# A change to a kernel

A Trainium2 kernel in raw Bass. Each change is traced through the code before it is run; then its result is given, and at the end why.

## The kernel

This version passes the check below. Parts that the changes do not touch are left out, as marked.

~~~python
import concourse.bass as bass
from concourse import mybir
from contextlib import ExitStack, contextmanager
import numpy as np
P=128
F32=mybir.dt.float32; F16=mybir.dt.float16; BF16=mybir.dt.bfloat16; U32=mybir.dt.uint32
ALU = mybir.AluOpType
ACT = mybir.ActivationFunctionType
X_AX=mybir.AxisListType.X
NB,T,D,NH=8,512,256,256
C=16
I=128; NE=16; NX=NE+1
HEADS,DH,PM=16,64,4
# ... lines 14 to 17 left out
RANK=8
# ... lines 19 to 26 left out
    return nc.Fori(0,n,engines=bass.OrderedEngineSet([eng.engine]),hint_back_edge=True)
# ... lines 28 to 41 left out
            def _(pool):
                nc.gpsimd.memset(ident[:,:],0.0).then_inc(s,1)
                pool.wait_ge(s,1)
                nc.gpsimd.affine_select(out=ident[:,:],in_=ident[:,:],compare_op=ALU.not_equal,fill=1.0,base=0,pattern=[[-1,P]],channel_multiplier=1).then_inc(s,1)
                pool.wait_ge(s,2)
def dense_stage(nc, XT, HT, x, xT, condT, wT_in, h0T, loads):
    with ExitStack() as ctx:
        sb=lambda n,s,d=F32: ctx.enter_context(nc.sbuf_tensor("mod_"+n,s,d))
        sem=ctx.enter_context(semaphores(nc,"mod_"))
        W=sb("W",[P,2,D]); xn=sb("xn",[P,2,2,2*D]); wy=sb("wy",[P,2,2,D]); sq=sb("sq",[P,2,D]); rt=sb("rt",[P,D]); dn=sb("dn",[P,D]); eps=sb("eps",[P,1]); ones=sb("ones",[P,P]); ysc=sb("ysc",[P,2,NB])
        ps_n=ctx.enter_context(nc.psum_tensor("mod_ps_n",[P,512],F32)); ps_d=ctx.enter_context(nc.psum_tensor("mod_ps_d",[P,2,2,512],F32))
        x_in=[sem(f"x_in{i}") for i in range(2)]; w_in,h_in,xt_in,rest_in,const,yscaled,modded,squared,summed,rooted,inverted,mixed,kept=[sem(n) for n in "w_in,h_in,xt_in,rest_in,const,yscaled,modded,squared,summed,rooted,inverted,mixed,kept".split(",")]
        block=ctx.enter_context(nc.Block())
        @block.sync
        def _(sp):
            ctx.enter_context(nc.allow_non_contiguous_dma(reason="a few small vectors"))
            sp.dma_start(h0T[:,:,:],condT).then_inc(h_in,16)
            sp.dma_start(W[:,:,:],wT_in.rearrange("(k p) o -> p k o",p=P)).then_inc(w_in,16)
            for b in range(NB):
                if b>=2: sp.wait_ge(mixed,b-1)
                sp.dma_start(xn[:,b%2],x[b].rearrange("(k i h) f -> i k (h f)",k=2,h=2)).then_inc(x_in[b%2],16)
            sp.dma_start(XT[:,:,:,:],xT).then_inc(xt_in,16)
            for dst,src in loads: sp.dma_start(dst,src).then_inc(rest_in,16)
            sp.wait_ge(xt_in,16); sp.wait_ge(rest_in,16*len(loads))
        @block.gpsimd
        def _(pool):
            nc.gpsimd.memset(ones[:,:],1.0).then_inc(const,1)
            nc.gpsimd.memset(eps[:,:],1e-8).then_inc(const,1)
# ... lines 70 to 87 left out
        def _(act):
            act.wait_ge(const,2)
            for b in range(NB):
                act.wait_ge(summed,b+1)
                if b: act.wait_ge(inverted,b)
                nc.scalar.activation(rt[:,:],ps_n[:,0:D],ACT.Sqrt,bias=eps[:,0:1]).then_inc(rooted,1)
        @block.tensor
        def _(pe):
            pe.wait_ge(const,2)
            for b in range(NB):
                pe.wait_ge(squared,b+1)
                if b: pe.wait_ge(rooted,b)
                for k in range(2): i=nc.tensor.matmul(ps_n[:,0:D],ones[:,:],sq[:,k],start=(k==0),stop=(k==1))
                i.then_inc(summed,1)
                pe.wait_ge(x_in[b%2],16*(b//2+1))
                if b>=2: pe.wait_ge(kept,b-1)
                for f in range(2):
                    for h in range(2):
                        for k in range(2): i=nc.tensor.matmul(ps_d[:,b%2,f,h*D:(h+1)*D],xn[:,b%2,k,h*D+f*P:h*D+(f+1)*P],wy[:,b%2,k],start=(k==0),stop=(k==1))
                i.then_inc(mixed,1)
def nystrom_stage(nc, HT, wqkv, out_w, out_b, conv, xg, ident, taps_dram):
    with ExitStack() as ctx:
        sb=lambda n,s,d=F32: ctx.enter_context(nc.sbuf_tensor("lm_"+n,s,d))
# ... lines 111 to 121 left out
            def _(pool):
                nc.gpsimd.memset(line[:,:],0.0).then_inc(zeroed,1)
                nc.gpsimd.memset(one[:,:],1.0).then_inc(const,1)
                nc.gpsimd.memset(qbd[:,:,:,:],0.0).then_inc(const,1)
                nc.gpsimd.memset(klbd[:,:,:],0.0).then_inc(const,1)
                nc.gpsimd.memset(bd[:,:],0.0).then_inc(const,1)
                nc.gpsimd.memset(A2b[:,:,:],0.0).then_inc(const,1)
                pool.wait_ge(const,5)
                for h in range(2): nc.gpsimd.memset(bd[h*DH:(h+1)*DH,h*DH:(h+1)*DH],1.0).then_inc(const,1)
            @block.sync
            def _(sp):
                sp.wait_ge(zeroed,1)
                sp.dma_start(line[:,P-1:P-1+TAPS],conv).then_inc(conv_in,16)
                sp.wait_ge(conv_in,16)
                sp.dma_start(taps_dram,line[:,:].rearrange("h (a l) -> h a l",a=1).broadcast_to([LH,P,P-1+WIN])).then_inc(line_out,16)
                sp.wait_ge(line_out,16)
                L=P-1+WIN
                sp.dma_start(taps[:,:,:],bass.AP(taps_dram.tensor,P-1,[[L-1,P],[P*L,LH],[1,WIN]])).then_inc(taps_in,16)
                sp.wait_ge(taps_in,16)
# ... lines 141 to 324 left out
            def _(act):
                for it in range(PINV):
                    act.wait_ge(st,2+5*it+5)
                    nc.scalar.activation(f(zt),ps[2][:,:],ACT.Copy,scale=0.25).then_inc(ac,1)
                act.wait_ge(st,2+5*PINV+2)
                nc.scalar.activation(o[:,:,:],po[:,:,:],ACT.Copy).then_inc(ac,1)
def adjacency_stage(nc, XT, HT, xg, rows_in, cols_in, vals_in, wq_w, wk_w, wv_w, wv_b, cols_dram):
    I32=mybir.dt.int32
    with ExitStack() as ctx:
        sb=lambda n,s,d=F32: ctx.enter_context(nc.sbuf_tensor("adj_"+n,s,d))
        sem=ctx.enter_context(semaphores(nc,"adj_"))
        ones=sb("ones",[P,P]); alpha=sb("alpha",[P,T]); wv=sb("wv",[P,2,D]); bv=sb("bv",[P,2])
# ... lines 337 to 473 left out
        value,xled,sigd,squared,diffed,moved,mixed,doubled,enced=[sem(n) for n in "value,xled,sigd,squared,diffed,moved,mixed,doubled,enced".split(",")]
        xl=sb("xl",[P,2,2,T]); sg=sb("sg",[P,2,2,T]); en=sb("en",[P,2,2,T]); df=sb("df",[P,2,2,T])
        ps_v=ctx.enter_context(nc.psum_tensor("adj_v",[P,2,2,512],F32))
        block=ctx.enter_context(nc.Block())
        @block.tensor
        def _(pe):
            with pe.Fori(0,NB//2) as it:
                for s in range(2):
                    b=it*2+s
                    pe.wait_ge(xled,b-1) if s else pe.wait_ge(xled,it*2)
                    for o in range(2):
                        for k in range(2): i=nc.tensor.matmul(ps_v[:,s,o,:],wv[:,k,o*P:(o+1)*P],HT[:,k,bass.ds(b,1),:].rearrange("p a t -> p (a t)"),start=(k==0),stop=(k==1))
                    i.then_inc(value,1)
# ... lines 487 to 502 left out
        def _(act):
            with act.Fori(0,NB//2) as it:
                for s in range(2):
                    b=it*2+s
                    act.wait_ge(xled,b+1)
                    act.wait_ge(moved,b-1) if s else act.wait_ge(moved,it*2)
                    nc.scalar.activation(sg[:,s],xl[:,s],ACT.Sigmoid,scale=-1.0).then_inc(sigd,1)
                    act.wait_ge(sigd,b+1)
                    nc.scalar.activation(sg[:,s],sg[:,s],ACT.Square).then_inc(squared,1)
# ... lines 512 to 527 left out
def lstm_stage(nc, XT, HT, wx, wh, bias, h0T, g, W2, ident, T=T):
    with ExitStack() as ctx:
        sb=lambda n,s,d=F32: ctx.enter_context(nc.sbuf_tensor(n,s,d))
        sem=ctx.enter_context(semaphores(nc,"lstm_"))
# ... lines 532 to 542 left out
        ones=sb("ones_rows",[P,C//2*NB],F16)
# ... lines 544 to 552 left out
        hT,b2,wT,wR=[g[n] for n in ("hT","b2","wT","wR")]
        w2_in=sem("w2_in"); generated=sem("generated"); sp_passed=sem("sp_passed"); biased=sem("biased"); rows=sem("rows"); w_hi=sem("w_hi")
        block=ctx.enter_context(nc.Block())
# ... lines 556 to 560 left out
        def _(sp):
            with loop(nc,sp,NIT) as it:
                sp.wait_ge(generated,it+1)
                sp.sem_inc(sp_passed,1)
                for k in range(2):
                    piece=W2[k*P:(k+1)*P,:].rearrange("p (a n) -> p a n",n=PIECE)[:,bass.ds((it>>1).with_bounds(min_val=0,max_val=7),1),:].rearrange("p a n -> p (a n)")
                    sp.dma_start(w2[:,k,bass.ds(RANK//2-(it&1)*(RANK//2),PIECE)],piece).then_inc(w2_in,16)
# ... lines 568 to 698 left out
def attention_core(nc, XT, HT, c_):
    NP_,BPI,PM,rope=c_.pairs,c_.batch_per_turn,c_.pm,c_.rope
    W_=NP_*P
    S=NP_*BPI
    QT=T//P
# ... lines 704 to 721 left out
    with ExitStack() as ctx:
        sb=lambda n,s,d=F32: ctx.enter_context(nc.sbuf_tensor(c_.name+"_"+n,s,d))
        sem=ctx.enter_context(semaphores(nc,c_.name+"_"))
# ... lines 725 to 738 left out
        h_hi,h_ready,cleared,proj,evac,turned,summed,hi,lo,pm_kept=[sem(n) for n in "h_hi,h_ready,cleared,proj,evac,turned,summed,hi,lo,pm_kept".split(",")]
        v_done,v_hi,v_low,tail_done,tail_kept,tail_low=[sem(n) for n in "v_done,v_hi,v_low,tail_done,tail_kept,tail_low".split(",")]
        s_done,maxed,m_step,m_ready,m_turned,m_copied=[sem(n) for n in "s_done,maxed,m_step,m_ready,m_turned,m_copied".split(",")]
        st_done,exped,p_low,pv_done,inverted,o_ready,o_turned,o_kept=[sem(n) for n in "st_done,exped,p_low,pv_done,inverted,o_ready,o_turned,o_kept".split(",")]
        o_done=[sem(f"o_done{m}") for m in range(2)]; added=[sem(f"added{m}") for m in range(2)]
        pe_passed=sem("pe_passed")
        def sliced(X,k,it): return X[:,k,bass.ds(it,1),:].rearrange("p a t -> p (a t)")
        block=ctx.enter_context(nc.Block())
# ... lines 747 to 898 left out
        def _(dve):
# ... lines 900 to 907 left out
            def rotate(it,j):
                n,what=divmod(j,2)
                if rope:
                    if j: dve.wait_ge(summed,it*2*S+j)
# ... lines 912 to 914 left out
                else:
                    if j>1: dve.wait_ge(lo,it*2*S+j-1)
                    dve.wait_ge(proj,it*2*S+j+1)
                    nc.vector.tensor_scalar(rot_of(j),pj[:,:],c_.bias(batch(it,n),what,n%NP_),c_.gate(batch(it,n),n%NP_),ALU.add,ALU.mult).then_inc(evac,1)
# ... lines 919 to 926 left out
            def split_max(it,n):
# ... lines 928 to 936 left out
                nc.vector.scalar_tensor_tensor(out=lo_,in0=mx[:,:,0:4],scalar=-1.0,in1=hi_,op0=ALU.mult,op1=ALU.subtract).then_inc(m_ready,1)
# ... lines 938 to 945 left out
            def low_values(it,n):
                dve.wait_ge(v_hi,it*S+n+1)
                nc.vector.tensor_tensor(V[:,n%4,0:QT,1,:,0:DH],vo[:,:].rearrange("p (t h d) -> p t h d",t=QT,h=2),V[:,n%4,0:QT,0,:,0:DH],ALU.subtract).then_inc(v_low,1)
            def normalise(it,n):
                dve.wait_ge(pv_done,it*S*QT+n*QT+QT)
                if n: dve.wait_ge(o_turned,it*S+n)
                sums=acc[:,:,0:QT*(DH+1)].rearrange("p h (a d) -> p h a d",a=QT)
                nc.vector.reciprocal(inv[:,:,:],sums[:,:,:,DH]).then_inc(inverted,1)
                dve.wait_ge(inverted,it*S+n+1)
                nc.vector.tensor_tensor(o32[:,:,:,:].rearrange("p a h d -> p h a d"),sums[:,:,:,0:DH],inv[:,:,:].rearrange("p h (a o) -> p h a o",o=1).broadcast_to([P,2,QT,DH]),ALU.mult).then_inc(o_ready,1)
            def add_outputs(it,n,m):
                b=it*BPI+n//NP_; src=(pj,vo)[m]
                dve.wait_ge(o_done[m],b+1)
                if rope: nc.vector.tensor_tensor(sliced(XT,m,b),sliced(XT,m,b),src[:,:],ALU.add).then_inc(added[m],1)
                else: nc.vector.scalar_tensor_tensor(out=sliced(XT,m,b),in0=src[:,:],scalar=c_.bo[:,m:m+1],in1=sliced(XT,m,b),op0=ALU.add,op1=ALU.add).then_inc(added[m],1)
# ... lines 961 to 989 left out
        def _(act):
            act.wait_ge(cleared,6)
            def high(it,j):
                n,what=divmod(j,2)
                if what and rope: nc.scalar.activation(QK[:,n%4,1,:,0:PM],c_.pmk[:,n%NP_],ACT.Copy).then_inc(pm_kept,1)
                act.wait_ge(summed if rope else evac,it*2*S+j+1)
                dst=QK[:,n%4,1,0,PM:PM+T] if what else QK[:,n%4,0,0,0:T]
                nc.scalar.activation(dst,rot_of(j),ACT.Copy).then_inc(hi,1)
            def keep_max(it,n):
                act.wait_ge(m_turned,it*S+n+1)
                nc.scalar.activation(mT[:,:],mtp[:,0:T],ACT.Copy).then_inc(m_copied,1)
# ... lines 1001 to 1012 left out
            def high_values(it,n):
                act.wait_ge(v_done,it*S+n+1)
                nc.scalar.activation(V[:,n%4,0:QT,0,:,0:DH],vo[:,:].rearrange("p (t h d) -> p t h d",t=QT,h=2),ACT.Copy).then_inc(v_hi,1)
            def keep_tail(it,n):
# ... lines 1017 to 1019 left out
                nc.scalar.activation(tail[:,:,:],by_head(st_ps[0:PM,0,T-P:T]),ACT.Copy).then_inc(tail_kept,1)
            def keep_outputs(it,n):
                act.wait_ge(o_turned,it*S+n+1)
                if rope: nc.scalar.activation(ao[:,n%NP_,:],vo[:,:],ACT.Copy).then_inc(o_kept,1)
                else: nc.scalar.activation(ao[:,n%NP_,:],vo[:,:],ACT.Identity,scale=c_.gate(batch(it,n),n%NP_),bias=c_.gated_bias(batch(it,n),n%NP_)).then_inc(o_kept,1)
            def high_tokens(it,n):
                if n>=NP_*HB: act.wait_ge(v_done,it*S+(n//NP_-HB+1)*NP_)
                if rope and n>=NP_*HB: act.wait_ge(tail_done,it*S+(n//NP_-HB+1)*NP_)
                for k in range(2):
                    nc.scalar.activation(h_of(n)[:,0,k,PM:PM+T],sliced(HT,k,batch(it,n)),ACT.Copy).then_inc(h_hi,1)
# ... lines 1030 to 1057 left out
        def _(pool):
# ... lines 1059 to 1061 left out
            def sum_up(it,j):
                if j: pool.wait_ge(lo,it*2*S+j)
                pool.wait_ge(turned,it*2*S+j+1)
                nc.gpsimd.tensor_tensor(rot_of(j),ab[:,0],ab[:,1],ALU.add).then_inc(summed,1)
            def low(it,j):
# ... lines 1067 to 1069 left out
                nc.gpsimd.tensor_tensor(dst[:,1],rot_of(j),dst[:,0],ALU.subtract).then_inc(lo,1)
            def split_tail(it,n):
                pool.wait_ge(tail_kept,it*S+n+1)
                v=V[0:PM,n%4,QT,:,:,0:DH]
                nc.gpsimd.tensor_tensor(v[:,1],tail[:,:,:],v[:,0],ALU.subtract).then_inc(tail_low,1)
            def low_tokens(it,n):
                for k in range(2):
                    pool.wait_ge(h_hi,2*(it*BPI+n//NP_)+k+1)
                    nc.gpsimd.tensor_tensor(h_of(n)[:,1,k,PM:PM+T],sliced(HT,k,batch(it,n)),h_of(n)[:,0,k,PM:PM+T],ALU.subtract).then_inc(h_ready,1)
# ... lines 1079 to 1095 left out
def attention_stage(nc, XT, HT, w_qkvT, w_outT, pmT, pmV, rope, ident):
    with ExitStack() as ctx:
        sb=lambda n,s,d=F32: ctx.enter_context(nc.sbuf_tensor("att_"+n,s,d))
        sem=ctx.enter_context(semaphores(nc,"att_"))
        w=sb("w",[P,2,2,3*INNER_],F16)
        wo=sb("wo",[P,PAIRS,D]); tab=sb("rope",[P,2,T]); pmk=sb("pmk",[P,PAIRS,2,PM],F16); pmv=sb("pmv",[PM,PAIRS,2,P],F16)
        after=sb("after",[P,P],BF16); ones=sb("ones",[P,P],BF16); identb=sb("identb",[P,P],BF16); identh=sb("identh",[PM,P],F16)
        with ExitStack() as c1:
# ... lines 1104 to 1109 left out
            def _(sp):
                for c in range(NCH):
                    if c>=2: sp.wait_ge(lo,c-1)
                    sp.dma_start(st[:,c%2],w_qkvT[:,c*512:(c+1)*512].rearrange("(k p) n -> p k n",p=P)).then_inc(ld[c%2],16)
                    if c==0: sp.dma_start(pk32[:,:,:],pmT).then_inc(ldk,16)
                    if c==1:
                        sp.dma_start(wo[:,:,:],w_outT.rearrange("(a p) n -> p a n",p=P)).then_inc(ld2,16)
                        sp.dma_start(tab[:,:,:],rope).then_inc(ld2,16)
                        sp.dma_start(pv32[:,:,:],pmV.rearrange("m n h d -> m n (h d)")).then_inc(ldk,16)
                sp.wait_ge(ld2,32)
            @block.scalar
            def _(act):
                for c in range(NCH):
                    act.wait_ge(ld[c%2],16*(c//2+1))
                    nc.scalar.activation(w[:,0,:,c*512:(c+1)*512],st[:,c%2],ACT.Copy).then_inc(hi,1)
            @block.vector
            def _(dve):
                nc.vector.tensor_copy(identb[:,:],ident[:,:]).then_inc(pmh,1)
                nc.vector.tensor_copy(identh[:,:],ident[0:PM,:]).then_inc(pmh,1)
                dve.wait_ge(ldk,32)
                nc.vector.tensor_copy(pmk[:,:,0],pk32[:,:,:]).then_inc(pmh,1)
                nc.vector.tensor_copy(pmv[:,:,0],pv32[:,:,:]).then_inc(pmh,1)
                dve.wait_ge(pmh,4)
                nc.vector.tensor_tensor(pmk[:,:,1],pk32[:,:,:],pmk[:,:,0],ALU.subtract).then_inc(pmh,1)
                nc.vector.tensor_tensor(pmv[:,:,1],pv32[:,:,:],pmv[:,:,0],ALU.subtract).then_inc(pmh,1)
                for c in range(NCH):
                    dve.wait_ge(hi,c+1)
                    nc.vector.tensor_tensor(w[:,1,:,c*512:(c+1)*512],st[:,c%2],w[:,0,:,c*512:(c+1)*512],ALU.subtract).then_inc(lo,1)
            @block.gpsimd
            def _(pool):
                n=[0]
                def step(i):
                    n[0]+=1; i.then_inc(g,1); pool.wait_ge(g,n[0])
                step(nc.gpsimd.memset(after[:,:],0.0))
                step(nc.gpsimd.affine_select(out=after[:,:],in_=after[:,:],compare_op=ALU.is_ge,fill=MASKED,base=0,pattern=[[-1,P]],channel_multiplier=1))
                step(nc.gpsimd.memset(ones[:,:],1.0))
        c=Core(); c.pairs=PAIRS; c.rope=True; c.pm=PM; c.w=w; c.wo=wo; c.tab=tab; c.pmk=pmk; c.pmv=pmv; c.after=after; c.ones=ones; c.identb=identb; c.identh=identh; c.ident=ident; c.name='att'
        c.batch_per_turn=BPI_ATT; c.h_buffers=BPI_ATT; c.w_of=lambda n: w
        attention_core(nc,XT,HT,c)
# ... lines 1149 to 1155 left out
def ffn0_stage(nc, XT, HT, Wq,bq,Wk,bk,Wv,bv,Wr,br,Wo,bo, ident, g_dram, i_dram):
    with ExitStack() as ctx:
        sb=lambda n,s,d=F32: ctx.enter_context(nc.sbuf_tensor("sel_"+n,s,d))
        I32=mybir.dt.int32
        NP0=K0//2
        gate=sb("gate",[P,NB,NP0]); idx=sb("idx",[1,NB*K0],I32); bias=sb("bias",[P,NB,3,NP0]); wo=sb("wo",[P,NP0,D]); bo_s=sb("bo",[P,2])
        identb=sb("identb",[P,P],BF16); ones=sb("ones",[P,P],BF16); gated_bias=sb("gated_bias",[P,NB,NP0])
        with ExitStack() as c1:
            sb1=lambda n,s,d=F32: c1.enter_context(nc.sbuf_tensor("pick_"+n,s,d))
            sem=c1.enter_context(semaphores(nc,"pick_"))
            wr=sb1("wr",[P,2,H0]); brs=sb1("br",[1,H0]); one=sb1("one",[1,NB]); hm=sb1("hm",[P,2,NB]); lg=sb1("lg",[NB,H0]); heads_i=sb1("heads_i",[P,NB*K0,H0],I32); heads=sb1("heads",[P,NB*K0,H0]); idb=sb1("idb",[P,NB*K0],I32); idf=sb1("idf",[P,NB*K0]); is_head=sb1("is_head",[P,NB*K0,H0]); term=sb1("term",[P,3,NB*K0,H0]); bt=sb1("bt",[P,3,H0]); sc=sb1("sc",[NB,8]); dist=sb1("dist",[NB,H0]); top=sb1("top",[NB,8]); ti=sb1("ti",[NB,8],U32); e4=sb1("e4",[NB,K0]); g=sb1("g",[NB,K0])
            pl=c1.enter_context(nc.psum_tensor("pick_l",[P,512],F32))
            ld,ldb,ids,mean,lgd,dv,ex,den,wr_out,picked,bl,e0s,all_biases,spread=[sem(n) for n in "ld,ldb,ids,mean,lgd,dv,ex,den,wr_out,picked,bl,e0s,all_biases,spread".split(",")]
# ... lines 1169 to 1190 left out
            def _(pool):
                nc.gpsimd.memset(one[:,:],1.0).then_inc(ids,1)
                nc.gpsimd.memset(ones[:,:],1.0).then_inc(ids,1)
                nc.gpsimd.iota(heads_i[:,:,:],pattern=[[0,NB*K0],[1,H0]],base=0,channel_multiplier=0).then_inc(ids,1)
            @block.tensor
            def _(pe):
                pe.wait_ge(ld,32); pe.wait_ge(ids,1); pe.wait_ge(mean,2)
                for k in range(2): nc.tensor.matmul(pl[0:NB,0:H0],hm[:,k,:],wr[:,k,:],start=(k==0),stop=False)
                nc.tensor.matmul(pl[0:NB,0:H0],one[:,:],brs[:,:],start=False,stop=True).then_inc(lgd,1)
            @block.scalar
            def _(act):
                act.wait_ge(dv,4)
                nc.scalar.activation(dist[:,:],lg[:,:],ACT.Exp,bias=sc[:,0:1],accum_out=sc[:,1:2]).then_inc(ex,1)
                act.wait_ge(dv,9)
                nc.scalar.activation(e4[:,:],top[:,0:K0],ACT.Exp,bias=sc[:,2:3],accum_out=sc[:,3:4]).then_inc(ex,1)
                nc.scalar.activation(sc[:,4:5],sc[:,2:3],ACT.Exp).then_inc(ex,1)
            @block.vector
            def _(dve):
# ... lines 1209 to 1212 left out
                nc.vector.tensor_reduce(out=hm[:,:,:],in_=HT[:,:,:,:],axis=mybir.AxisListType.X,op=ALU.add).then_inc(mean,1)
# ... lines 1214 to 1217 left out
                step(nc.vector.reduce_max(sc[:,5:6],lg[:,:],axis=mybir.AxisListType.X))
                step(nc.vector.tensor_scalar(sc[:,0:1],sc[:,5:6],-1.0,None,ALU.mult))
                dve.wait_ge(ex,1)
                step(nc.vector.reciprocal(sc[:,6:7],sc[:,1:2]))
# ... lines 1222 to 1227 left out
                step(nc.vector.reciprocal(sc[:,6:7],sc[:,7:8]))
# ... lines 1229 to 1235 left out
                for q in range(3):
                    for h in range(2):
                        r=slice(h*DH,(h+1)*DH)
                        i=nc.vector.tensor_reduce(out=bias[r,:,q,:],in_=term[r,q].rearrange("p (b n h) e -> p b n h e",n=NP0,h=2)[:,:,:,h],axis=mybir.AxisListType.X,op=ALU.add)
                step(i)
                dve.wait_ge(bl,32)
                step(nc.vector.tensor_tensor(gated_bias[:,:,:],bias[:,:,2,:],gate[:,:,:],ALU.mult))
        w=sb("w",[P,2,2,2,3*K0*DH],F16); wst=sb("wst",[P,2,3*K0*DH])
        c=Core(); c.pairs=NP0; c.rope=False; c.pm=0; c.w=w; c.wo=wo; c.ones=ones; c.identb=identb; c.ident=ident; c.name='picked'
        c.bo=bo_s
        c.batch_per_turn=2; c.h_buffers=2; c.w_of=lambda n: w[:,(n//NP0)%2]
        c.bias=lambda b,what,n: bias[:,bass.ds(b,1),what,n]
        c.gate=lambda b,n: gate[:,bass.ds(b,1),n]
        c.gated_bias=lambda b,n: gated_bias[:,bass.ds(b,1),n]
        sel=ctx.enter_context(semaphores(nc,"sel_")); w_loaded=sel("w_loaded"); w_hi=sel("w_hi"); c.w_ready=sel("w_ready")
        def select(nc,block,ctx_,hi):
            @block.sync
            def _(sp):
                with sp.Fori(0,NB+2) as it:
                    sp.wait_ge(c.w_ready,it)
                    for kk in range(K0):
                        r=sp.value_load(idx[0:1,bass.ds((it%NB)*K0+kk,1)],min_val=0,max_val=H0-1)
                        for q,src in enumerate((Wq,Wk,Wv)):
                            at=q*K0*DH+kk*DH
                            sp.dma_start(wst[:,:,at:at+DH],src[:,bass.ds(r*DH,DH)].rearrange("(k p) n -> p k n",p=P)).then_inc(w_loaded,16)
        c.select=select
        def high_weights(act,b,n):
            act.wait_ge(w_loaded,(b+1)*16*3*K0)
            nc.scalar.activation(c.w_of(n)[:,0],wst[:,:,:],ACT.Copy).then_inc(w_hi,1)
        def low_weights(pool,b,n):
            pool.wait_ge(w_hi,b+1)
            nc.gpsimd.tensor_tensor(c.w_of(n)[:,1],wst[:,:,:],c.w_of(n)[:,0],ALU.subtract).then_inc(c.w_ready,1)
        c.high_weights=high_weights; c.low_weights=low_weights
        attention_core(nc,XT,HT,c)
def cond1_stage(nc, XT, HT, g):
    BR=NB*RANK
    with ExitStack() as ctx:
# ... lines 1273 to 1345 stand in the diff
    return wall[:,part,x,at:at+n] if isinstance(x,int) else wall[:,part,bass.ds(x,1),at:at+n].rearrange("p a n -> p (a n)")
def rnn_dispatch_stage(nc, XT, HT, Wx, Wh, bias, h0T, gate_w, gate_b, swg, swu, swd, ewg, ewu, ewd, ident, wall, tile_row, last_row, group_experts, pad, pad_row, rows_dram):
    with ExitStack() as ctx:
        sb=lambda n,s,d=F32: ctx.enter_context(nc.sbuf_tensor("rnn_"+n,s,d))
        sem=ctx.enter_context(semaphores(nc,"rnn_"))
        NHALF=T//C; NL=NHALF//2-1; W=C//2*NB; I32=mybir.dt.int32
        NT=NB*T//P; REGION=NB*T+P; FULL=2*NT; ROW=D+2; SPARE=2*NB*T; JUNK=NE*(NB*T+2*P)
        banks=ctx.enter_context(nc.psum_tensor("rnn_banks",[P,2,2,512],F32))
        ps=lambda n: ctx.enter_context(nc.psum_tensor("rnn_"+n,[P,512],F32))
        pl=ps("logits"); pr=ps("rows"); pu=ps("up"); pc=ps("count")
        pa=pr[:,D:2*D]
        wx=sb("wx",[P,2,D]); wh=sb("wh",[P,2,D]); b=sb("b",[1,D])
        xs=sb("xs",[P,2,2,2,2,C//2,NB],F16)
        xf=sb("xf",[P,2,2,C//2,NB]); zeros=sb("zeros",[P,C//2,NB])
        wxp=sb("wxp",[P,2,2,D],F16); whp=sb("whp",[P,2,2,D],F16); bp=sb("bp",[P,D],F16); bhi=sb("bhi",[1,D],F16)
        hp=sb("hp",[P,2,2,NB],F16); hist=sb("hist",[P,2,2,NB,C]); ones=sb("ones",[P,W],F16)
        gw=sb("gw",[P,2,NE]); gb=sb("gb",[P,NE]); ones_f=sb("ones_f",[P,P]); before=sb("before",[P,P],BF16); all_ones=sb("all_ones",[P,P],BF16)
        wst=sb("wst",[P,2,3*D]); hs=sb("hs",[P,2,2,P],F16); gbr=sb("gbr",[P,NE]); lg=sb("lg",[P,NE]); xc=sb("xc",[P,2,P]); sgu=sb("sgu",[P,P]); t1=sb("t1",[P,P]); tg=sb("tg",[P,P]); hid=sb("hid",[P,2,P],F16)
        sv=sb("sv",[P,NE]); top=sb("top",[P,8]); topi=sb("topi",[P,8],U32); topf=sb("topf",[P,2]); tot=sb("tot",[P,1]); oh=sb("oh",[P,2,NE]); picked=sb("picked",[P,NE],BF16)
        gate=sb("gate",[P,2,2]); dest=sb("dest",[P,2,2]); dest_i=sb("dest_i",[P,2],I32); expert_i=sb("expert_i",[P,NE],I32); expert=sb("expert",[P,NE]); start=sb("start",[P,NE]); slot=sb("slot",[P,NE])
        slot_of=sb("slot_of",[P,2]); row_i=sb("row_i",[P,2],I32); row_of=sb("row_of",[P,2,2],U32); xrow=sb("xrow",[P,2,ROW],I32); pad_i=sb("pad_i",[P,2,NE],I32); lane_i=sb("lane_i",[P,1],I32); lane=sb("lane",[P,1])
        count_i=sb("count_i",[P,NT],I32); limits=sb("limits",[P,NT]); has=sb("has",[P,NE,NT],BF16); tau=sb("tau",[P,NE]); digit_i=sb("digit_i",[P,FULL//4],I32); digit_f=sb("digit_f",[P,FULL//4]); digits=sb("digits",[P,FULL//4]); one_digit=sb("one_digit",[P,FULL//4])
        first_row=sb("first_row",[P,NE]); held=sb("held",[P,NE]); full=sb("full",[P,NE]); upto=sb("upto",[P,NE]); unit=sb("unit",[P,NE]); te=sb("te",[P,1]); tk=sb("tk",[P,1]); last_e=sb("last_e",[P,1])
        loaded=sem("loaded"); init=sem("init"); zeroed=sem("zeroed"); wsplit=sem("wsplit"); h0split=sem("h0split")
        x_fp32=sem("x_fp32"); x_hi=sem("x_hi"); x_staged=sem("x_staged"); x_projected=sem("x_projected")
        pre_ready=sem("pre_ready"); hi_ready=sem("hi_ready"); h_fp32=sem("h_fp32"); h_ready=sem("h_ready")
        gate_loaded=sem("gate_loaded"); w_loaded=[sem(f"w_loaded{i}") for i in range(2)]; w_hi=sem("w_hi"); w_lo=sem("w_lo"); spare_sent=sem("spare_sent"); pads_made=sem("pads_made")
        hs_hi=sem("hs_hi"); hs_lo=sem("hs_lo"); logits=sem("logits"); bias_made=sem("bias_made"); listed=sem("listed"); packed=sem("packed"); bias_kept=sem("bias_kept"); biased=sem("biased"); x_added=sem("x_added"); sig=sem("sig"); row_turned=sem("row_turned"); row_hi=sem("row_hi"); row_lo=sem("row_lo"); chosen=sem("chosen"); counts=sem("counts")
        up_done=sem("up_done"); up_sig=sem("up_sig"); product=sem("product"); hid_hi=sem("hid_hi"); hid_lo=sem("hid_lo"); acc_done=sem("acc_done"); kept=sem("kept")
        tagged=[sem(f"tagged{c}") for c in range(2)]; sent=[sem(f"sent{c}") for c in range(2)]; dv=sem("dv"); first_rows=sem("first_rows"); dve_passed=sem("dve_passed"); pool_passed=sem("pool_passed")
        def pre(st,par): return banks[:,st,par,0:2*W].rearrange("p (u s b) -> p u s b",u=2,b=NB)
        def h_tile(k,sp): return hist[:,k,sp].rearrange("p b s -> p (b s)")
        base=HT[:,:,:,:].rearrange("p k b t -> p (k b t)").rearrange("p (j d) -> p j d",d=D)
        block=ctx.enter_context(nc.Block())
        @block.sync
        def _(sp):
            def load_expert(buf,g,u,d):
                for q,w in ((0,g),(2*I,u)): sp.dma_start(wst[:,buf,q:q+2*I].rearrange("p (k i) -> p k i",k=2),w.rearrange("(k p) i -> p k i",p=P)).then_inc(w_loaded[buf],16)
# ... lines 1384 to 1386 left out
            sp.dma_start(b[0:1,:],bias.rearrange("(a n) -> a n",a=1)).then_inc(loaded,16)
# ... lines 1388 to 1394 left out
            with loop(nc,sp,NL) as it:
                sp.wait_ge(w_lo,3*it+6)
                one=[w[bass.ds(it,1)].rearrange("e a c -> (e a) c") for w in (ewg,ewu,ewd)]
                load_expert(0,*one)
        @block.gpsimd
        def _(pool):
            nc.gpsimd.memset(ones[:,:],1.0).then_inc(init,1)
# ... lines 1402 to 1407 left out
            def stage(st,half,done):
                n=0
                for par in range(2):
                    for k in range(2):
                        src=XT[:,k,:,:].rearrange("p b (s q) -> p q s b",q=2)[:,par]
                        n+=1
                        nc.gpsimd.tensor_copy(xf[:,k,par], src[:,bass.ds(half,C//2),:]).then_inc(x_fp32,1)
                        pool.wait_ge(x_fp32, done+n)
                        nc.gpsimd.tensor_tensor(xs[:,st,0,k,par], xf[:,k,par], zeros[:,:,:], ALU.add).then_inc(x_hi,1)
                        pool.wait_ge(x_hi, done+n)
                        nc.gpsimd.tensor_tensor(xs[:,st,1,k,par], xf[:,k,par], xs[:,st,0,k,par], ALU.subtract).then_inc(x_staged,1)
# ... lines 1419 to 1435 left out
            def scatter(buf,c):
                nc.gpsimd.indirect_dma_start(rows_dram[:,:],bass.IndirectOffsetOnAxis(row_of[:,buf,c:c+1],0),xrow[:,buf,:],None).then_inc(sent[c],16)
            def add_state(tile,buf):
# ... lines 1439 to 1441 left out
                for k in range(2):
                    src=XT[:,k,:,at:at+C] if isinstance(tile,int) else XT[:,k,:,bass.ds(at,C)]
# ... lines 1444 to 1472 left out
        def _(pe):
            def project(st,n):
                par,u,c=n//14,n//7%2,n%7
                out=pre(st,par)[:,u]
                if c==0: return nc.tensor.matmul(out, bp[:,u*P:u*P+P], ones[:,:], start=(u==0),stop=False,skip_group_check=True)
                k,(wpart,xpart)=(c-1)//3,((0,0),(1,0),(0,1))[(c-1)%3]
                return nc.tensor.matmul(out, wxp[:,wpart,k,u*P:u*P+P], xs[:,st,xpart,k,par], start=False,stop=False,skip_group_check=True)
# ... lines 1480 to 1484 left out
            def downward(n):
                wpart,xpart=((0,0),(1,0),(0,1))[n]
                return nc.tensor.matmul(pa,hid[:,xpart],expert_weights(wall,wpart,NE,"down",0),start=False,stop=(n==2),skip_group_check=True)
# ... lines 1488 to 1536 left out
            pe.wait_ge(w_hi,3); pe.wait_ge(w_lo,3); pe.wait_ge(bias_kept,1)
# ... lines 1538 to 1551 left out
        def _(act):
            def high_weights(buf,x,q):
                dst=wall[:,0,x,q*D:(q+1)*D] if isinstance(x,int) else wall[:,0,bass.ds(x,1),q*D:(q+1)*D].rearrange("p a n -> p (a n)")
                nc.scalar.activation(dst,wst[:,buf,q*D:(q+1)*D],ACT.Copy).then_inc(w_hi,1)
            def tile_work(cs,tile,sp):
                if cs==0:
                    act.wait_ge(h_fp32,tile*C+C)
                    nc.scalar.activation(hs[:,0],hist[:,:,sp].rearrange("p k b s -> p k (b s)"),ACT.Copy).then_inc(hs_hi,1)
# ... lines 1560 to 1562 left out
                if cs==4:
                    act.wait_ge(row_turned,tile+1)
                    act.wait_ge(sent[1],16*tile+16)
                    nc.scalar.activation(xrow[:,sp,:].bitcast(F16)[:,0:D],pr[:,0:D],ACT.Copy).then_inc(row_hi,1)
# ... lines 1567 to 1569 left out
                if cs==11:
                    act.wait_ge(product,tile+1)
                    nc.scalar.activation(hid[:,0],tg[:,:],ACT.Copy).then_inc(hid_hi,1)
                if cs==15:
                    act.wait_ge(acc_done,tile+1)
                    to=base[:,tile] if isinstance(tile,int) else base[:,bass.ds(tile,1)].rearrange("p a d -> p (a d)")
                    nc.scalar.activation(to,pa,ACT.Copy).then_inc(kept,1)
# ... lines 1577 to 1605 left out
        def _(dve):
# ... lines 1607 to 1611 left out
            def low_weights(buf,x,q,count):
                dve.wait_ge(w_hi,count)
                dst=[wall[:,part,x,q*D:(q+1)*D] if isinstance(x,int) else wall[:,part,bass.ds(x,1),q*D:(q+1)*D].rearrange("p a n -> p (a n)") for part in range(2)]
                nc.vector.tensor_tensor(dst[1],wst[:,buf,q*D:(q+1)*D],dst[0],ALU.subtract).then_inc(w_lo,1)
# ... lines 1616 to 1618 left out
            def tile_work(cs,tile,sp):
                if cs==0: at[0],n[0]=tile*PER+setup,0
                if cs==1:
                    dve.wait_ge(hs_hi,tile+1)
                    nc.vector.tensor_tensor(hs[:,1],hist[:,:,sp].rearrange("p k b s -> p k (b s)"),hs[:,0],ALU.subtract).then_inc(hs_lo,1)
# ... lines 1624 to 1637 left out
                if cs==6:
                    dve.wait_ge(row_hi,tile+1)
                    words=xrow[:,sp,:].bitcast(F16)
                    nc.vector.tensor_tensor(words[:,D:2*D],pr[:,0:D],words[:,0:D],ALU.subtract).then_inc(row_lo,1)
# ... lines 1642 to 1660 left out
                if cs==12:
                    dve.wait_ge(hid_hi,tile+1)
                    nc.vector.tensor_tensor(hid[:,1],tg[:,:],hid[:,0],ALU.subtract).then_inc(hid_lo,1)
# ... lines 1664 to 1671 left out
            def step(half,cs,st):
                dve.wait_ge(h_fp32, half*C+cs+1)
                nc.vector.tensor_tensor(hp[:,:,1], hist[:,:,st,:,cs], hp[:,:,0], ALU.subtract).then_inc(h_ready,1)
            dve.wait_ge(loaded,48)
            for m,(src,dst) in enumerate(((wx[:,:,:],wxp),(wh[:,:,:],whp))):
# ... lines 1677 to 1679 left out
                nc.vector.tensor_tensor(lo,src,hi,ALU.subtract).then_inc(wsplit,1)
# ... lines 1681 to 1684 left out
            nc.vector.tensor_tensor(bp[32:33,:],b[0:1,:],bhi[0:1,:],ALU.subtract).then_inc(wsplit,1)
            for k in range(2):
                nc.vector.tensor_copy(hp[:,k,0],h0T[:,k]).then_inc(h0split,1)
                dve.wait_ge(h0split,2*k+1)
                nc.vector.tensor_tensor(hp[:,k,1],h0T[:,k],hp[:,k,0],ALU.subtract).then_inc(h0split,1)
# ... lines 1690 to 1745 left out
def expert_stage(nc, XT, HT, ident, wall, tile_row, last_row, group_experts, pad, pad_row, rows_dram, found_dram, out):
# ... lines 1747 to 1749 left out
    with ExitStack() as c2:
# ... lines 1751 to 1759 left out
        idh=sem2("identh"); loaded=[sem2(f"loaded{i}") for i in range(XB)]; turned=sem2("turned"); xt_kept=[sem2(f"turned_kept{i}") for i in range(2)]; up_done=sem2("up_done"); silu=sem2("silu"); product=sem2("product"); hi=sem2("hi"); lo=sem2("lo"); down=sem2("down"); y_kept=[sem2(f"y_kept{i}") for i in range(2)]; scattered=[sem2(f"scattered{i}") for i in range(YB)]
        pads_sent=sem2("pads_sent"); back=[sem2(f"back{i}") for i in range(2)]; paired=sem2("paired"); summed=sem2("summed"); stored=[sem2(f"stored{i}") for i in range(2)]
        block=c2.enter_context(nc.Block())
# ... lines 1763 to 1785 left out
        def _(pool):
            for e in range(NE):
                nc.gpsimd.indirect_dma_start(rows_dram[:,:],bass.IndirectOffsetOnAxis(pad_row[:,e:e+1],0),pad[:,e,:],None).then_inc(pads_sent,16)
            for g in range(NG):
                for i in range(G):
                    if i%2==0: pool.wait_ge(y_kept[i//2],g+1)
                    nc.gpsimd.indirect_dma_start(found_dram[:,:],bass.IndirectOffsetOnAxis(words(g,U32)[:,i,D:D+1],0),yt[:,g%YB,i],None).then_inc(scattered[g%YB],16)
# ... lines 1793 to 1825 left out
                        last=nc.tensor.matmul(pd[i//2][:,i%2],hid[:,g%2,xpart,i*P:(i+1)*P],expert_weights(wall,wpart,e,"down",0),start=(n==0 and i%2==0),stop=(n==2),skip_group_check=True)
# ... lines 1827 to 1884 left out
def prepare_stage(nc, wx, wh, bias, g, early, ident):
    with ExitStack() as ctx:
        sem1=ctx.enter_context(semaphores(nc,"gen_"))
        sq=ctx.enter_context(nc.sbuf_tensor("gen_sq",[NB,D],F32)); st=ctx.enter_context(nc.sbuf_tensor("gen_stats",[NB,5],F32)); cT=ctx.enter_context(nc.sbuf_tensor("gen_cT",[P,2,NB],F32))
        ps_c=ctx.enter_context(nc.psum_tensor("gen_ps_c",[P,512],F32)); ps_h=ctx.enter_context(nc.psum_tensor("gen_ps_h",[P,512],F32))
        const=sem1("const"); dv=sem1("dv"); root=sem1("root"); turned=sem1("turned"); hid=sem1("hid"); gel=sem1("gel"); doubled=sem1("doubled"); early_in=sem1("early_in"); weights_in=sem1("weights_in")
        c,w1,b1,ga,be,hT,ones,eps,mask=[g[n] for n in "c,w1,b1,gamma,beta,hT,ones,eps,mask".split(",")]
        block=ctx.enter_context(nc.Block())
        @block.sync
        def _(sp):
            ctx.enter_context(nc.allow_non_contiguous_dma(reason="a few small vectors"))
            for n,(to,given) in enumerate(early): sp.dma_start(to,given).then_inc(early_in if n<5 else weights_in,16)
        @block.gpsimd
        def _(pool):
            nc.gpsimd.memset(ones[:,:],1.0).then_inc(const,1)
            nc.gpsimd.memset(eps[:,:],float(np.finfo(np.float32).eps)).then_inc(const,1)
            nc.gpsimd.memset(st[:,4:5],1e-5).then_inc(const,1)
            nc.gpsimd.memset(mask[:,:],1.0).then_inc(const,1)
            pool.wait_ge(const,4)
            nc.gpsimd.affine_select(out=mask[:,:],in_=mask[:,:],compare_op=ALU.is_ge,fill=0.0,base=0,pattern=[[-RANK,NB]],channel_multiplier=1).then_inc(const,1)
            pool.wait_ge(const,5)
            nc.gpsimd.affine_select(out=mask[:,:],in_=mask[:,:],compare_op=ALU.is_ge,fill=0.0,base=RANK-1,pattern=[[RANK,NB]],channel_multiplier=-1).then_inc(const,1)
            pool.wait_ge(const,6)
# ... lines 1908 to 1928 left out
        def _(act):
            act.wait_ge(dv,5); act.wait_ge(const,3)
            nc.scalar.activation(st[:,2:3],st[:,1:2],ACT.Sqrt,scale=1.0/D,bias=st[:,4:5]).then_inc(root,1)
            act.wait_ge(hid,1)
            for k in range(2): i=nc.scalar.activation(hT[:,k],ps_h[:,k*NB:(k+1)*NB],ACT.Gelu,bias=b1[:,k:k+1])
            i.then_inc(gel,1)
            act.wait_ge(gel,1)
        @block.tensor
        def _(pe):
            pe.wait_ge(dv,7)
            for k in range(2): i=nc.tensor.transpose(ps_c[:,k*NB:(k+1)*NB],c[:,k*P:(k+1)*P],ident[0:NB,0:NB])
            i.then_inc(turned,1)
            pe.wait_ge(dv,9)
            for o in range(2):
                for k in range(2): i=nc.tensor.matmul(ps_h[:,o*NB:(o+1)*NB],w1[:,k,o*P:(o+1)*P],cT[:,k],start=(k==0),stop=(k==1))
            i.then_inc(hid,1)
def build(nc, a, out):
    with ExitStack() as ctx:
        sb=lambda n,s,d=F32: ctx.enter_context(nc.sbuf_tensor(n,s,d))
        XT=sb("XT",[P,2,NB,T]); HT=sb("HT",[P,2,NB,T]); ident=sb("ident",[P,P]); h0T=sb("h0T",[P,2,NB])
# ... lines 1949 to 1962 left out
        for n,shape in (("up",[P,2,D]),("down",[P,2,D]),("mask",[NB*RANK,NB]),("wT",[P,4,2,NB*RANK]),("wR",[NB*RANK,2,D]),("nw",[P,2]),("eps",[P,1]),("ones",[P,P])): g[n]=late.enter_context(nc.sbuf_tensor("adapt_"+n,shape,F32))
        soon=late.enter_context(ExitStack())
        for n,shape in (("c",[NB,D]),("w1",[P,2,D]),("b1",[P,2]),("b2",[P,4,2,RANK]),("gamma",[P,2]),("beta",[P,2]),("hT",[P,2,NB])): g[n]=soon.enter_context(nc.sbuf_tensor("gen_"+n,shape,F32))
        wx,wh,bias=[soon.enter_context(nc.sbuf_tensor("lstm_"+n,shape,F32)) for n,shape in (("wx",[P,2,4*NH]),("wh",[P,2,4*NH]),("bias",[1,4*NH]))]
# ... lines 1967 to 2016 left out
~~~

## The check

Each version is built for the chip and then run in the instruction-level simulator with its race detector on. The run must end, and the outputs must be finite and agree with the reference within bounds. A version can fail by a data race, a semaphore race, a deadlock, NaN or inf, wrong values, a read of memory that it has not written, or a refusal by the build. The simulator fills memory that was never written with NaN and refuses most reads of bytes that still belong to an earlier tile.

## Change 1, to the kernel above

~~~diff
--- before.py
+++ after.py
@@ -1273,73 +1273,148 @@
         sb=lambda n,s,d=F32: ctx.enter_context(nc.sbuf_tensor("adapt_"+n,s,d))
         sem=ctx.enter_context(semaphores(nc,"adapt_"))
         up,down,mask,wT,wR,nw,eps,ones=[g[n] for n in "up,down,mask,wT,wR,nw,eps,ones".split(",")]
-        u=sb("u",[BR,T]); v=sb("v",[BR,T]); mid=sb("mid",[P,2,T]); sq=sb("sq",[P,2,2,T]); rs=sb("rs",[P,2,T]); rr=sb("rr",[P,2,T])
-        ps_u=ctx.enter_context(nc.psum_tensor("adapt_ps_u",[P,512],F32)); ps_v=ctx.enter_context(nc.psum_tensor("adapt_ps_v",[P,512],F32)); ps_m=ctx.enter_context(nc.psum_tensor("adapt_ps_m",[P,2,512],F32)); ps_o=ctx.enter_context(nc.psum_tensor("adapt_ps_o",[P,2,512],F32)); ps_n=ctx.enter_context(nc.psum_tensor("adapt_ps_n",[P,2,512],F32))
-        u_done,u_kept,mid_done,gelled,v_done,v_kept,o_done,added,squared,summed,rooted,inverted,scaled=[sem(n) for n in "u_done,u_kept,mid_done,gelled,v_done,v_kept,o_done,added,squared,summed,rooted,inverted,scaled".split(",")]
+        XB=3
+        down16=sb("down16",[P,2,2,D],F16); up16=sb("up16",[P,2,2,D],F16); wT16=sb("wT16",[P,2,2,2,BR],F16); wR16=sb("wR16",[BR,2,2,D],F16)
+        xh=sb("xh",[P,XB,2,2,T],F16); u=sb("u",[BR,2,2,T],F16); v=sb("v",[BR,2,T],F16); mid=sb("mid",[P,2,2,2,T],F16); mid32=sb("mid32",[P,2,T]); sq=sb("sq",[P,2,T]); rs=sb("rs",[P,T]); rr=sb("rr",[P,T])
+        ps_u=ctx.enter_context(nc.psum_tensor("adapt_ps_u",[P,512],F32)); ps_v=ctx.enter_context(nc.psum_tensor("adapt_ps_v",[P,512],F32)); ps_m=ctx.enter_context(nc.psum_tensor("adapt_ps_m",[P,2,512],F32)); ps_o=ctx.enter_context(nc.psum_tensor("adapt_ps_o",[P,2,512],F32)); ps_n=ctx.enter_context(nc.psum_tensor("adapt_ps_n",[P,512],F32))
+        w_hi,w_lo,x_hi,x_first,x_lo,u_done,u_hi,u_lo,mid_done,mid_hi,gelled,mid_lo,v_done,v_hi,v_lo,o_done,added,squared,summed,rooted,inverted,scaled=[sem(n) for n in "w_hi,w_lo,x_hi,x_first,x_lo,u_done,u_hi,u_lo,mid_done,mid_hi,gelled,mid_lo,v_done,v_hi,v_lo,o_done,added,squared,summed,rooted,inverted,scaled".split(",")]
         block=ctx.enter_context(nc.Block())
-        def at_b(X,k,it): return X[:,k,bass.ds(it,1),:].rearrange("p a t -> p (a t)")
+        THREE=((0,0),(1,0),(0,1))
+        SLOTS=NB+3
         @block.tensor
         def _(pe):
-            with pe.Fori(0,NB) as it:
-                pe.wait_ge(u_kept,it)
-                for k in range(2): i=nc.tensor.matmul(ps_u[0:BR,:],wT[:,2,k,:],at_b(XT,k,it),start=(k==0),stop=(k==1))
-                i.then_inc(u_done,1)
-                pe.wait_ge(gelled,it)
+            def first_factor(b):
+                pe.wait_ge(x_lo,b) if b else pe.wait_ge(x_first,1)
+                if b: pe.wait_ge(u_lo,b)
+                n=0
+                for k in range(2):
+                    for wpart,xpart in THREE:
+                        last=nc.tensor.matmul(ps_u[0:BR,:],wT16[:,wpart,1,k,:],xh[:,b%XB,xpart,k],start=(n==0),stop=(n==5)); n+=1
+                last.then_inc(u_done,1)
+            def middle(b):
+                if b: pe.wait_ge(gelled,b); pe.wait_ge(mid_hi,b)
                 for o in range(2):
-                    for k in range(2): nc.tensor.matmul(ps_m[:,o,:],down[:,k,o*P:(o+1)*P],at_b(XT,k,it),start=(k==0),stop=False)
-                pe.wait_ge(u_kept,it+1)
-                for o in range(2): i=nc.tensor.matmul(ps_m[:,o,:],wR[:,1,o*P:(o+1)*P],u[:,:],start=False,stop=True)
-                i.then_inc(mid_done,1)
-                pe.wait_ge(gelled,it+1)
-                for k in range(2): i=nc.tensor.matmul(ps_v[0:BR,:],wT[:,1,k,:],mid[:,k],start=(k==0),stop=(k==1))
-                i.then_inc(v_done,1)
-                pe.wait_ge(added,it)
+                    n=0
+                    for k in range(2):
+                        for wpart,xpart in THREE:
+                            nc.tensor.matmul(ps_m[:,o,:],down16[:,wpart,k,o*P:(o+1)*P],xh[:,b%XB,xpart,k],start=(n==0),stop=False); n+=1
+                pe.wait_ge(u_lo,b+1)
                 for o in range(2):
-                    for k in range(2): nc.tensor.matmul(ps_o[:,o,:],up[:,k,o*P:(o+1)*P],mid[:,k],start=(k==0),stop=False)
-                pe.wait_ge(v_kept,it+1)
-                for o in range(2): i=nc.tensor.matmul(ps_o[:,o,:],wR[:,0,o*P:(o+1)*P],v[:,:],start=False,stop=True)
-                i.then_inc(o_done,1)
-            with pe.Fori(0,NB//2) as it:
-                for j in range(2):
-                    pe.wait_ge(squared,it*2+j+1)
-                    pe.wait_ge(rooted,it*2+j)
-                    for k in range(2): i=nc.tensor.matmul(ps_n[:,j,:],ones[:,:],sq[:,j,k],start=(k==0),stop=(k==1))
-                    i.then_inc(summed,1)
+                    for wpart,xpart in THREE: last=nc.tensor.matmul(ps_m[:,o,:],wR16[:,wpart,1,o*P:(o+1)*P],u[:,b%2,xpart],start=False,stop=(xpart==1))
+                last.then_inc(mid_done,1)
+            def second_factor(b):
+                pe.wait_ge(mid_lo,b+1)
+                if b: pe.wait_ge(v_lo,b)
+                n=0
+                for k in range(2):
+                    for wpart,xpart in THREE:
+                        last=nc.tensor.matmul(ps_v[0:BR,:],wT16[:,wpart,0,k,:],mid[:,b%2,xpart,k],start=(n==0),stop=(n==5)); n+=1
+                last.then_inc(v_done,1)
+            def outward(b):
+                if b: pe.wait_ge(added,b)
+                for o in range(2):
+                    n=0
+                    for k in range(2):
+                        for wpart,xpart in THREE:
+                            nc.tensor.matmul(ps_o[:,o,:],up16[:,wpart,k,o*P:(o+1)*P],mid[:,b%2,xpart,k],start=(n==0),stop=False); n+=1
+                pe.wait_ge(v_lo,b+1)
+                for o in range(2):
+                    for wpart,xpart in THREE: last=nc.tensor.matmul(ps_o[:,o,:],wR16[:,wpart,0,o*P:(o+1)*P],v[:,xpart],start=False,stop=(xpart==1))
+                last.then_inc(o_done,1)
+            def sums(b):
+                pe.wait_ge(squared,b+1)
+                if b: pe.wait_ge(rooted,b)
+                for k in range(2): last=nc.tensor.matmul(ps_n[:,:],ones[:,:],sq[:,k],start=(k==0),stop=(k==1))
+                last.then_inc(summed,1)
+            pe.wait_ge(w_lo,1)
+            first_factor(0)
+            pe.wait_ge(w_lo,4)
+            for s in range(SLOTS):
+                if s+1<NB: first_factor(s+1)
+                if s<NB: middle(s)
+                if 1<=s<=NB:
+                    second_factor(s-1)
+                    outward(s-1)
+                if 2<=s<NB+2: sums(s-2)
         @block.vector
         def _(dve):
-            with dve.Fori(0,NB) as it:
-                dve.wait_ge(u_done,it+1)
-                nc.vector.tensor_scalar(u[:,:],ps_u[0:BR,:],mask[:,bass.ds(it,1)],None,ALU.mult).then_inc(u_kept,1)
-                dve.wait_ge(v_done,it+1)
-                nc.vector.tensor_scalar(v[:,:],ps_v[0:BR,:],mask[:,bass.ds(it,1)],None,ALU.mult).then_inc(v_kept,1)
-                dve.wait_ge(o_done,it+1)
-                for k in range(2): i=nc.vector.tensor_tensor(at_b(HT,k,it),ps_o[:,k,:],at_b(XT,k,it),ALU.add)
-                i.then_inc(added,1)
-            with dve.Fori(0,NB//2) as it:
-                for j in range(2):
-                    dve.wait_ge(rooted,it*2+j+1)
-                    nc.vector.reciprocal(rr[:,j],rs[:,j]).then_inc(inverted,1)
-                    dve.wait_ge(inverted,it*2+j+1)
-                    for k in range(2):
-                        y=at_b(HT,k,it*2+j)
-                        nc.vector.scalar_tensor_tensor(out=y,in0=y,scalar=nw[:,k:k+1],in1=rr[:,j],op0=ALU.mult,op1=ALU.mult).then_inc(scaled,1)
+            def keep_first(b):
+                dve.wait_ge(u_done,b+1)
+                if b>=2: dve.wait_ge(mid_done,b-1)
+                nc.vector.tensor_scalar(u[:,b%2,0],ps_u[0:BR,:],mask[:,b:b+1],None,ALU.mult).then_inc(u_hi,1)
+                dve.wait_ge(u_hi,b+1)
+                nc.vector.scalar_tensor_tensor(out=u[:,b%2,1],in0=ps_u[0:BR,:],scalar=mask[:,b:b+1],in1=u[:,b%2,0],op0=ALU.mult,op1=ALU.subtract).then_inc(u_lo,1)
+            def keep_second(b):
+                dve.wait_ge(v_done,b+1)
+                if b: dve.wait_ge(o_done,b)
+                nc.vector.tensor_scalar(v[:,0],ps_v[0:BR,:],mask[:,b:b+1],None,ALU.mult).then_inc(v_hi,1)
+                dve.wait_ge(v_hi,b+1)
+                nc.vector.scalar_tensor_tensor(out=v[:,1],in0=ps_v[0:BR,:],scalar=mask[:,b:b+1],in1=v[:,0],op0=ALU.mult,op1=ALU.subtract).then_inc(v_lo,1)
+            def low_middle(b):
+                dve.wait_ge(gelled,b+1)
+                dve.wait_ge(mid_hi,b+1)
+                if b>=2: dve.wait_ge(o_done,b-1)
+                nc.vector.tensor_tensor(mid[:,b%2,1],mid32[:,:,:],mid[:,b%2,0],ALU.subtract).then_inc(mid_lo,1)
+            def add(b):
+                dve.wait_ge(o_done,b+1)
+                nc.vector.tensor_tensor(HT[:,:,b,:],ps_o[:,:,:],XT[:,:,b,:],ALU.add).then_inc(added,1)
+            def normalise(b):
+                dve.wait_ge(rooted,b+1)
+                if b: dve.wait_ge(scaled,b)
+                nc.vector.reciprocal(rr[:,:],rs[:,:]).then_inc(inverted,1)
+                dve.wait_ge(inverted,b+1)
+                for k in range(2): last=nc.vector.scalar_tensor_tensor(out=HT[:,k,b,:],in0=HT[:,k,b,:],scalar=nw[:,k:k+1],in1=rr[:,:],op0=ALU.mult,op1=ALU.mult)
+                last.then_inc(scaled,1)
+            dve.wait_ge(w_hi,1)
+            nc.vector.tensor_tensor(wT16[:,1],wT[:,1:3],wT16[:,0],ALU.subtract).then_inc(w_lo,1)
+            dve.wait_ge(x_hi,1)
+            nc.vector.tensor_tensor(xh[:,0,1],XT[:,:,0,:],xh[:,0,0],ALU.subtract).then_inc(x_first,1)
+            dve.wait_ge(w_hi,2)
+            nc.vector.tensor_tensor(down16[:,1],down[:,:,:],down16[:,0],ALU.subtract).then_inc(w_lo,1)
+            dve.wait_ge(w_hi,3)
+            nc.vector.tensor_tensor(wR16[:,1],wR[:,:,:],wR16[:,0],ALU.subtract).then_inc(w_lo,1)
+            keep_first(0)
+            dve.wait_ge(w_hi,4)
+            nc.vector.tensor_tensor(up16[:,1],up[:,:,:],up16[:,0],ALU.subtract).then_inc(w_lo,1)
+            for s in range(SLOTS):
+                if s+1<NB: keep_first(s+1)
+                if s>=3: normalise(s-3)
+                if 1<=s<=NB: keep_second(s-1)
+                if s<NB: low_middle(s)
+                if 1<=s<=NB: add(s-1)
         @block.scalar
         def _(act):
-            with act.Fori(0,NB) as it:
-                act.wait_ge(mid_done,it+1)
-                act.wait_ge(o_done,it)
-                for k in range(2): i=nc.scalar.activation(mid[:,k],ps_m[:,k,:],ACT.Gelu)
-                i.then_inc(gelled,1)
-            act.wait_ge(added,NB)
-            with act.Fori(0,NB//2) as it:
-                for j in range(2):
-                    act.wait_ge(summed,it*2+j) if j==0 else act.wait_ge(summed,it*2+j-1)
-                    for k in range(2): i=nc.scalar.activation(sq[:,j,k],at_b(HT,k,it*2+j),ACT.Square)
-                    i.then_inc(squared,1)
-                for j in range(2):
-                    act.wait_ge(summed,it*2+j+1)
-                    act.wait_ge(inverted,it*2+j)
-                    nc.scalar.activation(rs[:,j],ps_n[:,j,:],ACT.Sqrt,scale=1.0/D,bias=eps[:,0:1]).then_inc(rooted,1)
+            def high_x(b):
+                if b>=XB: act.wait_ge(mid_done,b-XB+1)
+                nc.scalar.activation(xh[:,b%XB,0],XT[:,:,b,:],ACT.Copy).then_inc(x_hi,1)
+            nc.scalar.activation(wT16[:,0],wT[:,1:3],ACT.Copy).then_inc(w_hi,1)
+            high_x(0)
+            nc.scalar.activation(down16[:,0],down[:,:,:],ACT.Copy).then_inc(w_hi,1)
+            nc.scalar.activation(wR16[:,0],wR[:,:,:],ACT.Copy).then_inc(w_hi,1)
+            high_x(1)
+            nc.scalar.activation(up16[:,0],up[:,:,:],ACT.Copy).then_inc(w_hi,1)
+            for s in range(SLOTS):
+                if 2<=s<NB+2:
+                    act.wait_ge(added,s-1)
+                    if s>=3: act.wait_ge(summed,s-2)
+                    nc.scalar.activation(sq[:,:,:],HT[:,:,s-2,:],ACT.Square).then_inc(squared,1)
+                if s>=3:
+                    act.wait_ge(summed,s-2)
+                    if s>=4: act.wait_ge(inverted,s-3)
+                    nc.scalar.activation(rs[:,:],ps_n[:,:],ACT.Sqrt,scale=1.0/D,bias=eps[:,0:1]).then_inc(rooted,1)
+                if s+2<NB: high_x(s+2)
+                if s<NB:
+                    act.wait_ge(mid_done,s+1)
+                    if s>=2: act.wait_ge(o_done,s-1)
+                    nc.scalar.activation(mid[:,s%2,0],ps_m[:,:,:],ACT.Gelu).then_inc(mid_hi,1)
+                    if s: act.wait_ge(mid_lo,s)
+                    nc.scalar.activation(mid32[:,:,:],ps_m[:,:,:],ACT.Gelu).then_inc(gelled,1)
+        @block.gpsimd
+        def _(pool):
+            for b in range(1,NB):
+                pool.wait_ge(x_hi,b+1)
+                if b>=XB: pool.wait_ge(mid_done,b-XB+1)
+                nc.gpsimd.tensor_tensor(xh[:,b%XB,1],XT[:,:,b,:],xh[:,b%XB,0],ALU.subtract).then_inc(x_lo,1)
 def expert_weights(wall,part,x,w,k):
     at={"gate":0,"up":2*I,"down":4*I}[w]+k*I
     n=D if w=="down" else I
~~~

### Trace

**1. The diff in order.**
- Buffers: `u,v,mid,sq,rs,rr` are replaced. New fp16 pairs are `down16,up16,wT16,wR16,xh` (3 slots)`,u` (2)`,v` (1)`,mid` (2). fp32 `mid32,sq,rs,rr` have one slot each.
- PSUM: `ps_n` goes from two banks to one. The others keep their sizes.
- Semaphores: 13 become 22.
- PE, DVE and ACT: the `Fori` loops are unrolled into an 11-slot schedule (`SLOTS=NB+3`).
- Pool: a new block makes the low halves of x for b=1..7.

**2. Space and shapes.**
PSUM takes 1+1+2+2+1=7 banks of 8. SBUF per partition was 24576 bytes and becomes 2048+2048+1024+2048+12288+4096+2048+8192+4096+4096+2048+2048=46080, a growth of about 21 KiB. `build` is printed only in part, so the exact total cannot be formed. XT and HT take 32 KiB each.
`wT` is `[P,4,2,NB*RANK]`, so `wT[:,1:3]` is [P,2,2,64] and matches `wT16[:,0]`. Index 1 there is old `wT[:,2]` (first factor) and index 0 is old `wT[:,1]` (second factor), as in the removed code. `wR16[:,wpart,1]` serves the middle and `wR16[:,wpart,0]` the output, also as before.

**3. Operand legality.**
The split matmuls are fp16 by fp16 into fp32 PSUM, each 512 columns in one bank. `sums` stays fp32. DVE's `scalar_tensor_tensor` in `keep_first` and `keep_second` takes one PSUM tensor and one SBUF tensor, and `add` reads `ps_o` plus XT, so neither has two PSUM inputs. All SBUF pairs start at partition 0. The Trainium skill's VectorE page ties its hang to inputs that start in different quadrants, which does not arise. The Pool operands `xh` and `XT` are both SBUF. ACT reads `ps_m[:,:,:]` as 1024 elements over two banks, under its 4K limit.

**4. Accumulation groups.**
In `middle`, o=0 and o=1 are separate banks. Each starts with n==0, and its last matmul has `stop=(xpart==1)`, the third entry of THREE. Can a second start clear an open group? `ps_m[:,1]` starts while `ps_m[:,0]` is open, but in another bank, and the PSUM page limits the clearing to the bank written. `ps_o` has the same form. `ps_u` and `ps_v` have six matmuls each, with one start and one stop.

**5. Weights and the first x.**
ACT raises `w_hi` to 1 (wT), x_hi=1, then w_hi 2 (down), 3 (wR), x_hi=2, w_hi 4 (up). DVE waits on 1,2,3,4 in the same order and raises `w_lo`. PE's `pe.wait_ge(w_lo,1)` covers both wT16 halves, because DVE had waited for the high one. `x_first` similarly covers both halves of xh slot 0. `pe.wait_ge(w_lo,4)` precedes any use of down16, up16 or wR16. Does DVE's `keep_first(0)`, placed before the up16 split, block it? It needs u_done=1, which PE issues before its wait for 4. The order is sound.

**6. The xh ring.**
`x_lo` reaches b when Pool finishes batch b, because Pool begins at b=1; `pe.wait_ge(x_lo,b)` is the right count. `high_x(3)` rewrites slot 0 after `mid_done>=1`, meaning middle(0) is finished. Is the earlier DVE low-half read of slot 0 over by then? PE had waited `x_first`. For b=4, middle(1) follows `x_lo>=1`, so Pool's read of slot 1 is over. Last, b=7 waits mid_done 5, meaning middle(4) on slot 1. Pool carries the same wait before its own write.

**7. u and ps_u.**
`first_factor(b)` waits `u_lo>=b`, so both DVE reads of ps_u for b-1 are done. keep_first(2) waits mid_done 1, the last reader of u slot 0. keep_first(7) waits 6, meaning middle(5), slot 1. The low half waits `u_hi>=b+1`, which matters because the VectorE page says the pipeline drain does not make a same-engine read safe.

**8. mid, mid32 and ps_m.**
`if b: pe.wait_ge(gelled,b); pe.wait_ge(mid_hi,b)` puts both waits under the condition, and both Gelu reads of b-1 end before ps_m is rewritten. At ACT s=2, mid slot 0 waits o_done 1, so outward(0) is done; outward(0) came after mid_lo 1, so DVE's read of the high half is done too. `mid32` waits `mid_lo>=s`, its previous read. `low_middle(b)` waits both Gelu results and, from b=2, o_done b-1. No gap is left in the two-slot rotation.

**9. v, ps_v, ps_o.**
second_factor(b) waits v_lo b, and keep_second(b) waits o_done b before overwriting the single v. outward(b) waits `added>=b` before ps_o and `v_lo>=b+1` before v. `add` raises `added` once per b, matching those counts.

**10. The normalisation.**
ACT at s=2 squares batch 0 after added 1. At s=3 it squares batch 1 after added 2 and summed 1, so sq is free. It then takes the root of batch 0. PE's sums(1) waits squared 2 and rooted 1, so ps_n has been read. At s=4 the root waits summed 2 and inverted 1. normalise(0) at DVE s=3 waits rooted 1. Does its HT write race with the Square read? rooted follows summed, which follows squared. The scaling's read of `rr` waits `inverted>=b+1`. The last root is at s=10, batch 7, waiting summed 8 and inverted 7; the last normalise waits rooted 8. The single `scaled` increment is on the later of two instructions in DVE's strict FIFO.

**11. Deadlock, slot by slot.**
PE slot t begins with first_factor(t+1), needing high_x(t+1) from ACT slot t-1 (or the prologue) and keep_first(t) from DVE slot t-1 (or the prologue). middle(t) needs gelled t from ACT slot t-1. ACT slot t first needs add(t-2) from DVE slot t-1 and sums(t-3) from PE slot t-1, then high_x(t+2) needs middle(t-1), and the Gelu needs middle(t), which comes early in PE slot t. DVE slot t needs first_factor(t+1), root(t-3) from ACT's same slot, then second_factor(t-1), whose mid_lo t came in DVE slot t-1, then gelled t+1, then outward(t-1). PE's sums(t-2) ends its slot and needs square(t-2), which ACT does at the start of slot t. Each same-slot edge points to an earlier item, so there is no cycle.
Slot 0: PE first_factor(1) gets x_lo 1 and u_lo 1; ACT high_x(2) has no wait; Gelu(0) gets mid_done 1. Slots 8 to 10 drain with the ranges already counted.

**12. Semaphores and values.**
Each new semaphore is raised by one engine only (x_first by DVE, x_lo by Pool), so no wait can be met by competing increments. Dropping the low-by-low product loses about 2^-22 relative, and fp16 low-half underflow about 3e-8 absolute; neither threatens the result for ordinary magnitudes. Overflow past 65504 would need activations far above what the printed stage suggests.

**13. Weighing.**
The riskiest new access is ACT's rewrite of `mid32` and the mid slots while DVE and PE lag. It is closed by `if s: act.wait_ge(mid_lo,s)` and `if s>=2: act.wait_ge(o_done,s-1)`. The remaining doubt is SBUF space, since `build` is printed only in part. A pass is forecast.

Verdict before the run: it passes the check (chance of passing: 88 in 100).

### Result

The version passed the check. It also gave the right result on a Trainium2 chip.

## Why change 1 passed

A near version failed with a data race:

~~~text
RaceCondition: Single-core race (core 0)
WRITE(adapt_rr) without proper synchronization with prior op READ(adapt_rr) which is DVE instruction #3817, but this WRITE is only synchronized with DVE instructions through #3815.
Prior Instruction I-8076 : DVE TensorScalarPtr out=[dt.float32@HT_set+7168:[[8192, 128], [1, 512]]] in=[dt.float32@HT_set+7168:[[8192, 128], [1, 512]], dt.float32@adapt_nw_set+1:[[2, 128], [1, 1]], dt.float32@adapt_rr_set:[[512, 128], [1, 512]]] op0=AluOpType.mult reverse0=False op1=AluOpType.mult reverse1=False apply_transpose=False is_tensor_scalar_addr=False is_scalar_tensor_tensor=True is_tensor_tensor_scan=False negate_second_output=False  update:S[adapt_scaled]++1
[cut]
~~~

From that version to this one:

~~~diff
--- before.py
+++ after.py
@@ -1361,4 +1361,5 @@
             def normalise(b):
                 dve.wait_ge(rooted,b+1)
+                if b: dve.wait_ge(scaled,b)
                 nc.vector.reciprocal(rr[:,:],rs[:,:]).then_inc(inverted,1)
                 dve.wait_ge(inverted,b+1)
~~~

The tight spot is the single `rr`. In `normalise(b)` the reciprocal overwrites it while the previous batch's two `scalar_tensor_tensor` reads may be unfinished. The line that orders them is `if b: dve.wait_ge(scaled,b)`, since `scaled` rises on the later of those reads.

The near version lacked only that line. Its message names DVE #3817, which reads `adapt_rr` and writes `HT_set+7168`: k=1 starts at 4096, and 3072/512 gives batch 6. The unprinted writer is likely batch 7's reciprocal.

Up to batch 6, other waits happen to order the pair. ACT's `act.wait_ge(added,s-1)` precedes its root, and the matching `add` follows the earlier `normalise` on DVE's FIFO queue. At s=10 that wait is gone, because `2<=s<NB+2` ends at 9, and DVE slot 9 has no `add` after `normalise(6)`. ACT's last root waits `summed` 8, which reaches back only to DVE's `add(7)` in slot 8, and `inverted` 7, which is batch 6's reciprocal, likely the #3815 of the message.

The deciding rule comes from the message: same-engine order on DVE does not count as synchronization for this write after a read. The VectorE skill page measures a missing semaphore as harmful for a read after a write; it does not settle the reverse order. The near version on a chip: not run.

The trace in hindsight. The forecast was right. Steps 6 to 9 decided most of it by recounting the rings of `xh`, `u`, `mid` and `v`, and those counts hold: `high_x(7)` waits 5, `keep_first(7)` waits 6. The gap is step 10: it closes the read of `rr` with `inverted>=b+1` and places the `scaled` increment, but never quotes `if b: dve.wait_ge(scaled,b)` and never tests the rewrite of `rr`. Step 13 therefore names `mid32` and the mid slots as riskiest, and leaves the place that failed in the near version unexamined. The pass settles the open doubts of steps 2 and 12, SBUF space and value range, which rested on left-out lines and an assumption about magnitudes.

To carry over. When a loop is unrolled into a skewed schedule with one-slot buffers, check each rewrite against its previous reader on the same engine, and do so in the last slots, where waits that ordered the pair by accident have run out.
